# A change to a kernel

A Trainium2 kernel in raw Bass for eight cores. Each change is traced through the code before it is run; then its result is given, and at the end why.

## The inputs

From the reference program:

~~~python
kernel_name = 'mk_macaron_d1_jaxref_2048_9d6e54'
def setup_inputs(seed: int = 0):
    np.random.seed(seed)
    _w = jnp.asarray
    def _L0_attn_setup():
        import jax, jax.numpy as jnp
        import numpy as np
        EPS = 1.1920929e-07
        def _rms(x):
            return x * jax.lax.rsqrt(jnp.mean(x * x, axis=-1, keepdims=True) + EPS)
        key = jax.random.key(seed)
        k0, k1, k2, k3 = jax.random.split(key, 4)
        B, S, D, DFF = (4, 2048, 2048, 8192)
        x = jax.random.normal(k0, (B, S, D), dtype=jnp.float32)
        w_qkv = jax.random.normal(k1, (3 * D, D), dtype=jnp.float32) * 0.02
        w_swiglu = jax.random.normal(k2, (2 * DFF, D), dtype=jnp.float32) * 0.02
        w_out = jax.random.normal(k3, (D, DFF), dtype=jnp.float32) * 0.02
        return {'x': x, 'w_qkv': w_qkv, 'w_swiglu': w_swiglu, 'w_out': w_out}
    _L0_attn_in = _L0_attn_setup()
    def _L0_ffn_setup():
        import jax, jax.numpy as jnp
        import numpy as np
        NUM_EXPERTS_PER_TOK = 2
        key = jax.random.key(seed)
        k1, k2, k3, k4 = jax.random.split(key, 4)
        B, S, D, O, E = (4, 2048, 2048, 2048, 8)
        x = jax.random.normal(k1, (B, S, D), dtype=jnp.float32)
        gate_w = jax.random.normal(k2, (E, D), dtype=jnp.float32) * (1.0 / np.sqrt(D))
        expert_w = jax.random.normal(k3, (E, O, D), dtype=jnp.float32) * (1.0 / np.sqrt(D))
        expert_b = jax.random.normal(k4, (E, O), dtype=jnp.float32) * 0.01
        return {'x': x, 'gate_w': gate_w, 'expert_w': expert_w, 'expert_b': expert_b}
    _L0_ffn_in = _L0_ffn_setup()
    _d = {
        "L0_attn_x": _L0_attn_in["x"],
        "L0_attn_w_qkv": _L0_attn_in["w_qkv"],
        "L0_attn_w_swiglu": _L0_attn_in["w_swiglu"],
        "L0_attn_w_out": _L0_attn_in["w_out"],
        "L0_ffn_gate_w": _L0_ffn_in["gate_w"],
        "L0_ffn_expert_w": _L0_ffn_in["expert_w"],
        "L0_ffn_expert_b": _L0_ffn_in["expert_b"],
    }
    _x0 = _d["L0_attn_x"]
    _d["L0_attn_x"] = jax.random.normal(jax.random.fold_in(jax.random.key(seed), 1), (8, 2048, 2048), dtype=_x0.dtype)
    del _x0
    return _d
~~~

## The kernel

This version passes the check below. Parts that the changes do not touch are left out, as marked.

~~~python
import numpy as np
import ml_dtypes
import concourse.bass as bass
import concourse.mybir as mybir
from concourse.bass_utils import run_bass_kernel_spmd
from contextlib import ExitStack
F32 = mybir.dt.float32
BF16 = mybir.dt.bfloat16
I32 = mybir.dt.int32
AF = mybir.ActivationFunctionType
ALU = mybir.AluOpType
AX = mybir.AxisListType
S = 2048
DM = 2048
DFF = 8192
NE = 8
NT = S // 128
ND = DM // 128
HALF = S // 2
NTH = NT // 2
EPS_RMS = 1.1920929e-07
EPS_LN = 1e-5
N_CORES = 8
ROW_BYTES = 8192
SB_BASE = 20448
SB_LIMIT = 229344
NBLK = 39
NEVEN = 20
MINB = 1
NQ = 16
WROW = 32768 // NQ
SKIP = 1 << 20
CREV, CTHR, CTOK = 0, 8, 24
CPOS = CTOK + NT
CODD = CPOS + NBLK
CVTH = CODD + NBLK
CSLOT = CVTH + NBLK
CQ = CSLOT + NBLK
CPART = CQ + NQ
CP16 = CPART + 1
NCST = CP16 + 1
def route_constants():
    p = np.arange(128, dtype=np.float32)[:, None]
    cst = np.zeros((128, NCST), np.float32)
    cst[:, CREV:CREV + 8] = 8.0 - np.arange(8)
    cst[:, CTHR:CTHR + 16] = 128.0 * np.arange(16)
    cst[:, CTOK:CTOK + NT] = 128.0 * np.arange(NT) + p
    step = np.arange(NBLK)
    cst[:, CPOS:CPOS + NBLK] = np.where(step % 2 == 0, step // 2, -1 - step // 2)
    cst[:, CODD:CODD + NBLK] = step % 2
    cst[:, CVTH:CVTH + NBLK] = np.where(step % 2 == 0, 0, NEVEN)
    cst[:, CSLOT:CSLOT + NBLK] = step + float(NBLK) * p
    cst[:, CQ:CQ + NQ] = np.arange(NQ)
    cst[:, CPART:CPART + 1] = p
    cst[:, CP16:CP16 + 1] = float(NQ) * p
    tail = np.zeros((128, NBLK, 4), np.int32)
    tail[:, :, 0] = S + np.arange(128)[:, None]
    tail[:, :, 1] = np.array([-1.0], np.float32).view(np.int32)[0]
    return cst, tail.reshape(128, NBLK * 4)
class Sem:
    __slots__ = ("h", "n")
    def __init__(self, nc, name):
        self.h = nc.alloc_semaphore(name)
        self.n = 0
    def inc(self, instr, k=1):
        instr.then_inc(self.h, k)
        self.n += k
        return instr
def build_program():
    nc = bass.Bass("TRN2", target_bir_lowering=False)
    d = nc.dram_tensor
    x_in = d("x", [S, DM], F32, kind="ExternalInput").ap()
    wqkvT_p2 = d("wqkvT_p2", [48, 128, DM], F32, kind="ExternalInput").ap()
    wuT_blk = d("wuT_blk", [64, 128, DM], F32, kind="ExternalInput").ap()
    wgT_blk = d("wgT_blk", [64, 128, DM], F32, kind="ExternalInput").ap()
    wout_blk = d("wout_blk", [4, 4, 128, 16 * 512], F32, kind="ExternalInput").ap()
    gateT = d("gateT", [DM, NE], F32, kind="ExternalInput").ap()
    expb = d("expb", [NE, DM], F32, kind="ExternalInput").ap()
    wexp_dram = d("wexp_d", [NE * 128 * NQ, WROW], F32, kind="ExternalInput").ap()
    y_out = d("y", [S, DM], F32, kind="ExternalOutput").ap()
    xs = d("xs", [S, DM], F32, kind="Internal").ap()
    def xsp(row):
        return xs, row
    scr_r = d("scr_r", [2, NT, 128], F32, kind="Internal").ap()
    qkv_dram = d("qkvd", [3 * DM, S], F32, kind="Internal").ap()
    c_ident_bf = nc.inline_tensor(np.eye(128, dtype=ml_dtypes.bfloat16), "c_ib").ap()
    c_ident_f = nc.inline_tensor(np.eye(128, dtype=np.float32), "c_if").ap()
    c_eps = nc.inline_tensor(
        np.tile(np.array([[EPS_LN, EPS_RMS, 1e-6, 0.0]], dtype=np.float32), (128, 1)),
        "c_eps").ap()
    cst_np, tail_np = route_constants()
    c_cst = nc.inline_tensor(cst_np, "c_cst").ap()
    c_tail = nc.inline_tensor(tail_np, "c_tail").ap()
    c_tri = nc.inline_tensor(np.triu(np.ones((128, 128)), 1).astype(ml_dtypes.bfloat16), "c_tri").ap()
    def at(name, shape, dtype, offset):
        offset += SB_BASE
        per = int(np.prod(shape[1:])) * mybir.dt.size(dtype)
        assert offset + per <= SB_LIMIT, f"sbuf overflow {name}: {offset + per}"
        return nc.alloc_sbuf_tensor_at(name, list(shape), dtype, offset=offset)
    o = [0]
    def nxt(name, shape, dtype):
        per = int(np.prod(shape[1:])) * mybir.dt.size(dtype)
        off = (o[0] + 31) // 32 * 32
        t = at(name, shape, dtype, off)
        o[0] = off + per
        return t
    ident_bf = nxt("ident_bf", [128, 128], BF16)
    ident_f = nxt("ident_f", [128, 128], F32)
    ones1_f = nxt("ones1_f", [1, 128], F32)
    gateT_bf = nxt("gateT_bf", [128, ND * NE], BF16)
    expb_bf = nxt("expb_bf", [128, DM], BF16)
    tri_bf = nxt("tri_bf", [128, 128], BF16)
    ones_bf = nxt("ones_bf", [128, 128], BF16)
    cst = nxt("cst", [128, NCST], F32)
    zeros = nxt("zeros", [128, HALF], F32)
    ceps = nxt("ceps", [128, 4], F32)
    assert o[0] <= 12288, o[0]
    o[0] = 12288
    lnsc = nxt("lnsc", [128, 48], F32)
    rq_all = nxt("rq_all", [128, NT], F32)
    rk_all = nxt("rk_all", [128, NT], F32)
    rqkT = nxt("rqkT", [NT, 128], F32)
    ln_tm_off = (o[0] + 31) // 32 * 32
    ln_tm = nxt("ln_tm", [128, DM], BF16)
    o[0] += 8192
    rqh_row = at("rqh_row", [1, HALF], F32, ln_tm_off)
    rkh_row = at("rkh_row", [1, HALF], F32, ln_tm_off + 4096)
    stats_all = nxt("stats_all", [128, NT * 8 * 6], F32)
    rkb = nxt("rkb", [128, HALF], F32)
    assert o[0] <= 49152, o[0]
    R1, R2, R2B, R3 = 49152, 114688, 147456, 180224
    yT = at("yT", [128, ND * S], BF16, R1)
    lnT = at("lnT", [128, ND * S], BF16, R2)
    h_sg = at("h_sg", [128, 16 * HALF], BF16, R2)
    wob = [at(f"wob{i}", [128, 16 * 512], BF16, R2B + i * 16384) for i in range(2)]
    wst = [at(f"wst{i}", [128, ND * 128], BF16, R3 + i * 4096) for i in range(2)]
    at1 = at("at1", [128, HALF], F32, R3 + 8192)
    at2 = at("at2", [128, HALF], F32, R3 + 12288)
    at3 = at("at3", [128, HALF], F32, R3 + 16384)
    at4 = at("at4", [128, HALF], F32, R3 + 20480)
    rqb = at("rqb", [128, HALF], F32, R3 + 24576)
    silu_t = at("silu_t", [128, HALF], F32, ln_tm_off)
    tmpout = [at(f"tmpout{i}", [128, 512], F32, ln_tm_off + 4096 + i * 2048)
              for i in range(4)]
    qkv_sb = [at(f"qkvsb{i}", [128, DM], F32, R3 + 8192 + i * 8192) for i in range(2)]
    accq = at("accq", [128, DM], F32, R1)
    acck = at("acck", [128, DM], F32, R1 + 8192)
    sq_t = at("sq_t", [128, DM], F32, R1 + 16384)
    ones_col = at("ones_col", [128, 1], F32, R1 + 24576)
    sk_row = at("sk_row", [1, DM], F32, R1 + 24608)
    vstrip = [at(f"vstrip{i}", [128, 512], F32, ln_tm_off + 8192 + i * 2048)
              for i in range(2)]
    ctx = ExitStack()
    pb = [ctx.enter_context(nc.psum_tensor(f"pb{i}", [128, 512], F32)) for i in range(8)]
    def pbf(i):
        return pb[i][:].bitcast(BF16)
    sems = {}
    def S_(name):
        if name not in sems:
            sems[name] = Sem(nc, "s_" + name)
        return sems[name]
    s_x = S_("x")
    s_pe = S_("pe")
    s_ve = S_("ve")
    s_se = S_("se")
    s_ev = S_("ev")
    s_ev2 = S_("ev2")
    s_sp = S_("sp")
    s_ad = S_("ad")
    s_od = S_("od")
    s_slq = [S_("slq0"), S_("slq1"), S_("slq2"), S_("slq3")]
    s_xl2 = [S_("xl2a"), S_("xl2b"), S_("xl2c"), S_("xl2d")]
    spill_q = [[], [], [], []]
    spill_all = []
    last_tr = [None]
    s_rr = S_("rr")
    adp_sems = [S_("adp0"), S_("adp1"), S_("adp2"), S_("adp3")]
    wsets = {}
    for nm in ("A", "B", "C", "D"):
        wsets[nm] = {"ld": [S_("wl" + nm + "0"), S_("wl" + nm + "1")], "i": 0, "done": []}
    def w_stream(g, setname, buf_list, src_ap):
        ws = wsets[setname]
        i = ws["i"]
        buf = buf_list[i % 2]
        if ws.get("pre"):
            sem, val = ws["pre"].pop(0)
            g.wait_ge(sem.h, val)
        if i >= 2:
            sem, val = ws["done"][i - 2]
            g.wait_ge(sem.h, val)
        ws["ld"][i % 2].inc(g.dma_start(
            out=buf[:], in_=src_ap, max_dma_last_dim=ROW_BYTES), 16)
        ws["i"] = i + 1
        return buf
    def vedge(v, instr):
        s_ve.inc(instr)
        v.wait_ge(s_ve.h, s_ve.n)
    def sedge(e, instr):
        s_se.inc(instr)
        e.wait_ge(s_se.h, s_se.n)
    blk_ctx = nc.Block()
    blk = blk_ctx.__enter__()
    s_bar = S_("bar")
    bar_n = [0]
    def barrier():
        bar_n[0] += 1
        tgt = 5 * bar_n[0]
        for ename in ("sync", "tensor", "vector", "scalar", "gpsimd"):
            def _f(e, tgt=tgt):
                e.drain()
                e.nop().then_inc(s_bar.h, 1)
                e.wait_ge(s_bar.h, tgt)
            getattr(blk, ename)(_f)
    s_cg = S_("cg")
    @blk.vector
    def _(v):
        v.memset(ones1_f[:], 1.0)
        s_ve.inc(v.memset(zeros[:], 0.0))
        s_ve.inc(v.memset(expb_bf[:], 0.0))
        s_ve.inc(v.memset(ones_bf[:], 1.0))
    @blk.sync
    def _(sy):
        s_x.inc(sy.dma_start(out=ident_bf[:], in_=c_ident_bf[:]), 16)
        s_x.inc(sy.dma_start(out=ceps[:], in_=c_eps[:]), 16)
        s_x.inc(sy.dma_start(out=ident_f[:], in_=c_ident_f[:]), 16)
        s_x.inc(sy.dma_start(out=cst[:], in_=c_cst[:]), 16)
        s_x.inc(sy.dma_start(out=tri_bf[:], in_=c_tri[:]), 16)
        sy.wait_ge(s_x.h, s_x.n)
    @blk.gpsimd
    def _(g):
        s_cg.inc(g.dma_start(out=gateT_bf[:].rearrange("p (c e) -> p c e", e=NE),
                             in_=gateT.rearrange("(c p) e -> p c e", p=128)), 16)
        g.wait_ge(s_ve.h, 2)
        s_cg.inc(g.dma_start(out=expb_bf[0:NE, :], in_=expb), 16)
        g.wait_ge(s_cg.h, s_cg.n)
    barrier()
    s_lnt = S_("lnt")
    ln2_tm = [at(f"ln2tm{i}", [128, DM], BF16, R3 + i * 4096) for i in range(2)]
    a1f32 = [at(f"a1f{i}", [128, DM], F32, R3 + 8192 + i * 8192) for i in range(2)]
    def emit_ln_stats(srcs, sb, pre_wait=()):
        n = len(srcs)
        L = lnsc
        @blk.vector
        def _(v):
            for s_, n_ in pre_wait:
                v.wait_ge(s_.h, n_)
            for ci in range(n):
                for i in range(4):
                    ins = v.bn_stats(stats_all[:, (sb + ci) * 24 + i * 6:
                                               (sb + ci) * 24 + (i + 1) * 6],
                                     srcs[ci][:, i * 512:(i + 1) * 512])
            vedge(v, ins)
            for ci in range(n):
                ins = v.bn_aggr(L[:, 2 * (sb + ci):2 * (sb + ci) + 2],
                                stats_all[:, (sb + ci) * 24:(sb + ci) * 24 + 24])
            vedge(v, ins)
    def emit_ln_batch(srcs, dst_lnT, col_of, rms_fold, accum_rows=None,
                      sb=0, prev_tr=None, pre_wait=(), skip_stats=False,
                      src_ready=None):
        n = len(srcs)
        L = lnsc
        mean_str = L[:, 2 * sb:2 * (sb + n):2]
        var_str = L[:, 2 * sb + 1:2 * (sb + n):2]
        rsd = L[:, 16 + sb:16 + sb + n]
        scl = L[:, 24 + sb:24 + sb + n]
        bia = L[:, 32 + sb:32 + sb + n]
        tmp = L[:, 40 + sb:40 + sb + n]
        if not skip_stats:
            emit_ln_stats(srcs, sb, pre_wait=pre_wait)
        @blk.scalar
        def _(e):
            e.wait_ge(s_ve.h, s_ve.n)
            sedge(e, e.activation(rsd, var_str, AF.Ln, bias=ceps[:, 0:1]))
            sedge(e, e.activation(rsd, rsd, AF.Exp, scale=-0.5))
        if rms_fold:
            @blk.vector
            def _(v):
                v.wait_ge(s_se.h, s_se.n)
                vedge(v, v.tensor_tensor(tmp, rsd, rsd, op=ALU.mult))
                vedge(v, v.tensor_tensor(tmp, var_str, tmp, op=ALU.mult))
            @blk.scalar
            def _(e):
                e.wait_ge(s_ve.h, s_ve.n)
                sedge(e, e.activation(tmp, tmp, AF.Ln, bias=ceps[:, 1:2]))
                sedge(e, e.activation(tmp, tmp, AF.Exp, scale=-0.5))
        @blk.vector
        def _(v):
            v.wait_ge(s_se.h, s_se.n)
            if rms_fold:
                vedge(v, v.tensor_tensor(scl, rsd, tmp, op=ALU.mult))
            else:
                vedge(v, v.tensor_copy(scl, rsd))
            ins = v.scalar_tensor_tensor(bia, mean_str, -1.0, scl,
                                         op0=ALU.mult, op1=ALU.mult)
            vedge(v, ins)
        affine_se = [0] * n
        affine_ve = [0] * n
        sc_ready = s_ve.n
        ad_marks = [adp_sems[0].n, adp_sems[1].n]
        width = dst_lnT.shape[1] // ND
        def emit_affine(ci):
            @blk.scalar
            def _(e):
                e.wait_ge(s_ve.h, sc_ready)
                if src_ready is not None:
                    e.wait_ge(src_ready[ci][0].h, src_ready[ci][1])
                if ci >= 2:
                    e.wait_ge(s_pe.h, tr_done[ci - 2])
                elif prev_tr is not None:
                    e.wait_ge(s_pe.h, prev_tr[ci])
                ins = e.activation(ln2_tm[ci % 2][:], srcs[ci][:], AF.Identity,
                                   bias=L[:, 32 + sb + ci:33 + sb + ci],
                                   scale=L[:, 24 + sb + ci:25 + sb + ci])
                s_se.inc(ins)
            affine_se[ci] = s_se.n
            if accum_rows is not None:
                @blk.vector
                def _(v):
                    if src_ready is not None:
                        v.wait_ge(src_ready[ci][0].h, src_ready[ci][1])
                    v.wait_ge(adp_sems[ci % 2].h, ad_marks[ci % 2])
                    ins = v.tensor_scalar(a1f32[ci % 2][:], srcs[ci][:],
                                          L[:, 24 + sb + ci:25 + sb + ci],
                                          L[:, 32 + sb + ci:33 + sb + ci],
                                          op0=ALU.mult, op1=ALU.add)
                    vedge(v, ins)
            affine_ve[ci] = s_ve.n
        tr_done = [0] * n
        emit_affine(0)
        for ci in range(n):
            col = col_of(ci)
            @blk.tensor
            def _(t):
                t.wait_ge(s_se.h, affine_se[ci])
                t.wait_ge(s_lnt.h, s_lnt.n)
                for h8 in range(2):
                    bank = 6 + h8
                    for i in range(8):
                        dt = h8 * 8 + i
                        ins = t.transpose(pbf(bank)[:, i * 128:(i + 1) * 128],
                                          ln2_tm[ci % 2][:, dt * 128:(dt + 1) * 128],
                                          ident_bf[:])
                    s_pe.inc(ins)
            tr_done[ci] = s_pe.n
            if accum_rows is not None:
                @blk.gpsimd
                def _(g):
                    g.wait_ge(s_ve.h, affine_ve[ci])
                    tgt_, r_ = xsp(accum_rows + ci * 128)
                    ins = g.dma_start(out=tgt_[r_:r_ + 128, :],
                                      in_=a1f32[ci % 2][:], accum_op=ALU.add)
                    adp_sems[ci % 2].inc(ins, 16)
                ad_marks[ci % 2] = adp_sems[ci % 2].n
            if ci + 1 < n:
                emit_affine(ci + 1)
            @blk.vector
            def _(v):
                for h8 in range(2):
                    v.wait_ge(s_pe.h, tr_done[ci] - 1 + h8)
                    bank = 6 + h8
                    src = pbf(bank)[:, 0:1024].rearrange("p (b i) -> p b i", b=8)
                    dsts = dst_lnT[:].rearrange("p (dt w) -> p dt w", dt=ND)[
                        :, h8 * 8:(h8 + 1) * 8, col:col + 128]
                    ins = v.tensor_copy(dsts, src)
                s_lnt.inc(ins)
                v.wait_ge(s_lnt.h, s_lnt.n)
        emit_ln_batch.last_affine = list(zip(affine_se, affine_ve))
        return tr_done
    MOE = 12288
    W_OFF = MOE
    YSB_OFF = W_OFF + 131072
    XROW_OFF = YSB_OFF + 16384
    XGT_OFF = XROW_OFF + 3 * 4096
    SEL_OFF = XGT_OFF + 8192
    WIDX_OFF = SEL_OFF + NBLK * 256
    SM_OFF = WIDX_OFF + NBLK * NQ * 4
    wexp = [at(f"wexp{i}", [128, 32768], BF16, W_OFF + i * 65536) for i in range(2)]
    ysb = [at(f"ysb{i}", [128, DM], F32, YSB_OFF + i * 8192) for i in range(2)]
    xrow = [at(f"xrow{i}", [128, DM], BF16, XROW_OFF + i * 4096) for i in range(3)]
    xgT = [at(f"xgT{i}", [128, DM], BF16, XGT_OFF + i * 4096) for i in range(2)]
    selT = at("selT", [128, NBLK * 128], BF16, SEL_OFF)
    widx = at("widx", [128, NBLK * NQ], I32, WIDX_OFF)
    xst = [at(f"xst{i}", [128, DM], F32, YSB_OFF + i * 8192) for i in range(3)]
    lnTc = [at(f"lnTc{i}", [128, DM], BF16, XGT_OFF + i * 4096) for i in range(2)]
    lnc = [at(f"lnc{i}", [128, DM], BF16, SEL_OFF + i * 4096) for i in range(3)]
    lnd = d("lnd", [S + 128, DM], BF16, kind="Internal").ap()
    lst = d("lst", [128 * NBLK, 4], I32, kind="Internal").ap()
    sm = [SM_OFF]
    def small(name, n, dtype):
        t = at(name, [128, n], dtype, sm[0])
        sm[0] += (n * mybir.dt.size(dtype) + 31) // 32 * 32
        return t
    bst = [small(f"bst{i}", 24, F32) for i in range(2)]
    mv = small("mv", 2 * NT, F32)
    rs = small("rs", NT, F32)
    nbias = small("nbias", NT, F32)
    nmean = small("nmean", NT, F32)
    lg = small("lg", 128, F32)
    lg2 = small("lg2", 128, F32)
    eqm = small("eqm", 128, F32)
    oh1 = small("oh1", 128, F32)
    oh2 = small("oh2", 128, F32)
    mx1 = small("mx1", NT, F32)
    mx2 = small("mx2", NT, F32)
    fr1 = small("fr1", NT, F32)
    fr2 = small("fr2", NT, F32)
    gex = small("gex", NT, F32)
    gw1 = small("gw1", NT, F32)
    gw2 = small("gw2", NT, F32)
    hotb = small("hotb", 128, BF16)
    totc = small("totc", 128, F32)
    cumc = small("cumc", 128, F32)
    exc = small("exc", 128, F32)
    cnt = small("cnt", NE, F32)
    cmp16 = small("cmp16", 128, F32)
    nbk = small("nbk", NE, F32)
    bend = small("bend", NE, F32)
    offe = small("offe", NE, F32)
    slv = small("slv", 128, F32)
    slf = small("slf", 2 * NT, F32)
    sli = small("sli", 2 * NT, I32)
    cmpg = small("cmpg", NBLK * NE, F32)
    eob = small("eob", NBLK, F32)
    posb = small("posb", NBLK, F32)
    use_e = small("use_e", NBLK, F32)
    new_e = small("new_e", NBLK, F32)
    uend = small("uend", 1, F32)
    sblk = small("sblk", 2 * NT, F32)
    sodd = small("sodd", 2 * NT, F32)
    sloc = small("sloc", 2 * NT, F32)
    wbase = small("wbase", NBLK, F32)
    slq = small("slq", 2 * NT, I32)
    tails = small("tails", 4 * NT, F32)
    metas = small("metas", 4 * NBLK, F32)
    gateb = small("gateb", NBLK, F32)
    assert sm[0] + SB_BASE <= SB_LIMIT, sm[0]
    def v3(t, n, dtype=None):
        return t[:].rearrange("p (a b) -> p a b", b=n)
    def emit_moe(tag, src, dst):
        s_xl = [S_(f"{tag}xl{i}") for i in range(3)]
        s_sto = [S_(f"{tag}sto{i}") for i in range(3)]
        s_tail = S_(tag + "tail")
        s_stat = S_(tag + "stat")
        s_rs = S_(tag + "rs")
        s_ln = S_(tag + "ln")
        s_tp = S_(tag + "tp")
        s_tcp = S_(tag + "tcp")
        s_lg = S_(tag + "lg")
        s_d = S_(tag + "d")
        s_hot = S_(tag + "hot")
        s_gx = S_(tag + "gx")
        s_ge = S_(tag + "ge")
        s_pre = S_(tag + "pre")
        s_slot = S_(tag + "slot")
        s_route = S_(tag + "route")
        s_sc = S_(tag + "sc")
        s_lst = [S_(f"{tag}lst{i}") for i in range(3)]
        s_pad = S_(tag + "pad")
        s_met = S_(tag + "met")
        s_xr = [S_(f"{tag}xr{i}") for i in range(3)]
        s_bt = S_(tag + "bt")
        s_xg = S_(tag + "xg")
        s_mm = S_(tag + "mm")
        s_meta = S_(tag + "meta")
        s_ea = S_(tag + "ea")
        s_ed = S_(tag + "ed")
        s_sa = [S_(f"{tag}sa{i}") for i in range(2)]
        s_w01 = [S_(f"{tag}wp{i}") for i in range(4)] + [S_(f"{tag}wq{i}") for i in range(4)]
        s_w = [[S_(f"{tag}w{i}_{j}") for j in range(4)] for i in range(2)]
        def mm_count(b):
            return 4 * (b + 1)
        @blk.sync
        def _(sy):
            s_tail.inc(sy.dma_start(out=lst.rearrange("(p b) w -> p (b w)", p=128), in_=c_tail), 16)
            for c in range(NT):
                if c >= 3:
                    sy.wait_ge(s_ln.h, c - 2)
                    sy.wait_ge(s_sto[c % 3].h, 16 * (c // 3))
                s_xl[c % 3].inc(sy.dma_start(
                    out=xst[c % 3][:], in_=src[c * 128:(c + 1) * 128, :]), 16)
                if c >= 1:
                    sy.wait_ge(s_ln.h, c)
                    s_lst[(c - 1) % 3].inc(sy.dma_start(
                        out=lnd[(c - 1) * 128:c * 128, :], in_=lnc[(c - 1) % 3][:]), 16)
            sy.wait_ge(s_ln.h, NT)
            s_lst[(NT - 1) % 3].inc(sy.dma_start(
                out=lnd[S - 128:S, :], in_=lnc[(NT - 1) % 3][:]), 16)
            s_pad.inc(sy.dma_start(out=lnd[S:S + 128, :].bitcast(F32), in_=zeros[:]), 16)
            sy.wait_ge(s_sc.h, 16 * 2 * NT)
            s_met.inc(sy.dma_start(out=metas[:].bitcast(I32),
                                   in_=lst.rearrange("(p b) w -> p (b w)", p=128)), 16)
            for i in range(2):
                sy.wait_ge(s_sa[i].h, 16 * ((NBLK + 1 - i) // 2))
        @blk.scalar
        def _(e):
            for c in range(NT):
                e.wait_ge(s_xl[c % 3].h, 16 * (c // 3 + 1))
                s_sto[c % 3].inc(e.dma_start(
                    out=dst[c * 128:(c + 1) * 128, :], in_=xst[c % 3][:]), 16)
                e.wait_ge(s_stat.h, c + 1)
                s_rs.inc(e.activation(rs[:, c:c + 1], mv[:, 2 * c + 1:2 * c + 2], AF.Ln,
                                      bias=ceps[:, 0:1]))
                e.wait_ge(s_rs.h, s_rs.n)
                s_rs.inc(e.activation(rs[:, c:c + 1], rs[:, c:c + 1], AF.Exp, scale=-0.5))
                e.wait_ge(s_rs.h, s_rs.n)
                s_rs.inc(e.activation(nbias[:, c:c + 1], nmean[:, c:c + 1], AF.Copy,
                                      scale=rs[:, c:c + 1]))
                e.wait_ge(s_rs.h, s_rs.n)
                if c >= 3:
                    e.wait_ge(s_lst[c % 3].h, 16 * (c // 3))
                    e.wait_ge(s_tp.h, 2 * (c - 2))
                s_ln.inc(e.activation(lnc[c % 3][:], xst[c % 3][:],
                                      AF.Identity, bias=nbias[:, c:c + 1],
                                      scale=rs[:, c:c + 1]))
            e.wait_ge(s_gx.h, 1)
            s_ge.inc(e.activation(gex[:], gex[:], AF.Exp))
            for b in range(NBLK):
                for ot in range(2):
                    e.wait_ge(s_mm.h, 4 * b + ot + 1)
                    if b == 0 and ot == 0:
                        e.wait_ge(s_meta.h, 1)
                    if ot == 0:
                        if b >= 2:
                            e.wait_ge(s_sa[b % 2].h, 16 * (b // 2))
                    s_ea.inc(e.activation(ysb[b % 2][:, ot * 512:(ot + 1) * 512],
                                          pb[(4 * b + ot) % 6][:], AF.Copy,
                                          scale=gateb[:, b:b + 1]))
        @blk.tensor
        def _(t):
            def logits(c):
                t.wait_ge(s_tcp.h, 2 * (c + 1))
                for dt in range(ND):
                    ins = t.matmul(pb[5][:, c * 8:(c + 1) * 8],
                                   lnTc[c % 2][:, dt * 128:(dt + 1) * 128],
                                   gateT_bf[:, dt * 8:(dt + 1) * 8],
                                   start=(dt == 0), stop=(dt == ND - 1))
                s_lg_pe.inc(ins)
            s_lg_pe = S_(tag + "lgpe")
            for c in range(NT):
                t.wait_ge(s_ln.h, c + 1)
                if c >= 2:
                    t.wait_ge(s_tcp.h, 2 * (c - 1))
                for h in range(2):
                    for i in range(8):
                        dt = h * 8 + i
                        ins = t.transpose(pbf(2 * (c % 2) + h)[:, i * 128:(i + 1) * 128],
                                          lnc[c % 3][:, dt * 128:(dt + 1) * 128],
                                          ident_bf[:])
                    s_tp.inc(ins)
                if c >= 1:
                    logits(c - 1)
            logits(NT - 1)
            t.wait_ge(s_hot.h, 1)
            t.matmul(pb[4][:, 0:128], tri_bf[:], hotb[:], start=True, stop=True)
            s_pre.inc(t.matmul(pb[4][:, 128:256], ones_bf[:], hotb[:], start=True, stop=True))
            def block_transposes(b):
                t.wait_ge(s_xr[b % 3].h, 16 * (b // 3 + 1))
                if b >= 1:
                    t.wait_ge(s_xg.h, 2 * b)
                for h in range(2):
                    for i in range(8):
                        dt = h * 8 + i
                        ins = t.transpose(pbf(6 + h)[:, i * 128:(i + 1) * 128],
                                          xrow[b % 3][:, dt * 128:(dt + 1) * 128],
                                          ident_bf[:])
                    s_bt.inc(ins)
            block_transposes(0)
            t.wait_ge(s_route.h, 1)
            for b in range(NBLK):
                t.wait_ge(s_xg.h, 2 * (b + 1))
                wbuf = wexp[b % 2]
                for ot in range(4):
                    i = 4 * b + ot
                    if b < 2:
                        t.wait_ge(s_w01[4 * b + ot].h, 16)
                    else:
                        t.wait_ge(s_w[b % 2][ot].h, 4 * NQ * (b // 2))
                    if i >= 6:
                        bb, oo = divmod(i - 6, 4)
# ... lines 580 to 594 left out
        def _(v):
            def after(ins):
                s_d.inc(ins)
                v.wait_ge(s_d.h, s_d.n)
            def copy_chunk(c):
                for h in range(2):
                    v.wait_ge(s_tp.h, 2 * c + h + 1)
                    s_tcp.inc(v.tensor_copy(lnTc[c % 2][:, h * 1024:(h + 1) * 1024],
                                            pbf(2 * (c % 2) + h)[:, 0:1024]))
# ... lines 604 to 624 left out
            def bc(t):
                return t[:].unsqueeze(2).to_broadcast([128, NT, 8])
# ... lines 627 to 709 left out
            after(v.tensor_scalar(use_e[:], use_e[:], -float(SKIP), float(SKIP),
                                  op0=ALU.mult, op1=ALU.add))
            after(v.tensor_scalar(wbase[:], eob[:], 128.0 * NQ, cst[:, CP16:CP16 + 1],
                                  op0=ALU.mult, op1=ALU.add))
            after(v.tensor_tensor(use_e[:], use_e[:], wbase[:], op=ALU.add))
            s_route.inc(v.tensor_tensor(
                v3(widx, NQ), use_e[:].unsqueeze(2).to_broadcast([128, NBLK, NQ]),
                cst[:, CQ:CQ + NQ].unsqueeze(1).to_broadcast([128, NBLK, NQ]), op=ALU.add))
            v.wait_ge(s_met.h, 16)
            met_3 = v3(metas, 4)
# ... lines 720 to 746 left out
        def _(g):
            row_cap = g.to_reg(NBLK * 128 - 1)
            tok_cap = g.to_reg(S - 1)
            lnd_cap = g.to_reg(S + 127)
            wrow_cap = g.to_reg(NE * 128 * NQ - 1)
            tok_i = v3(metas, 4).bitcast(I32)
            g.wait_ge(s_ln.h, 6)
            for par, ex in ((0, 0), (1, NE - 1)):
                for q in range(4):
                    s_w01[4 * par + q].inc(g.dma_start(
                        out=wexp[par][:, q * 8192:(q + 1) * 8192],
                        in_=wexp_dram[ex * 128 * NQ:(ex + 1) * 128 * NQ, :].rearrange(
                            "(p q) w -> p (q w)", q=NQ)[:, q * 8192:(q + 1) * 8192],
                        max_dma_last_dim=ROW_BYTES), 16)
            g.wait_ge(s_slot.h, 1)
# ... lines 762 to 774 left out
            def gather_rows(b):
                if b >= 3:
                    g.wait_ge(s_bt.h, 2 * (b - 2))
                s_xr[b % 3].inc(g.indirect_dma_start(
                    out=xrow[b % 3][:], out_offset=None, in_=lnd,
                    in_offset=bass.IndirectOffsetOnAxis(ap=tok_i[:, b, 0:1], axis=0),
                    bounds_check=lnd_cap, oob_is_err=True), 16)
            def add_rows(b):
                g.wait_ge(s_ea.h, 2 * (b + 1))
                g.wait_ge(s_ed.h, 2 * (b + 1))
                if b >= 1:
                    g.wait_ge(s_sa[(b - 1) % 2].h, 16 * ((b - 1) // 2 + 1))
                s_sa[b % 2].inc(g.indirect_dma_start(
                    out=dst, out_offset=bass.IndirectOffsetOnAxis(ap=tok_i[:, b, 0:1], axis=0),
                    in_=ysb[b % 2][:], in_offset=None,
                    bounds_check=tok_cap, oob_is_err=False, compute_op=ALU.add), 16)
# ... lines 791 to 793 left out
            for b in range(NBLK):
                for ot in range(4):
                    g.wait_ge(s_mm.h, 4 * b + ot + 1)
                    if b + 2 < NBLK:
                        for q in range(ot * NQ // 4, (ot + 1) * NQ // 4):
                            col = (b + 2) * NQ + q
                            s_w[b % 2][ot].inc(g.indirect_dma_start(
                                out=wexp[b % 2][:, q * WROW:(q + 1) * WROW], out_offset=None,
# ... lines 802 to 859 left out
    def a3_chain(half, fc, v_in_at2=False):
        SUBW = 512
# ... lines 862 to 901 left out
        def _(v):
            for s in range(2):
                v.wait_ge(s_qld2[s].h, qld[s])
                m_d1[s] = mv(v.tensor_tensor(at1[:, cs[s]], at1[:, cs[s]],
                                             rkb[:, cs[s]], op=ALU.mult))
                m_d3[s] = mv(v.tensor_tensor(at3[:, cs[s]], at3[:, cs[s]],
                                             rqb[:, cs[s]], op=ALU.mult))
        @blk.scalar
        def _(e):
            for s in range(2):
                e.wait_ge(s_ve.h, m_d1[s])
                m_s1[s] = ms(e.activation(at1[:, cs[s]], at1[:, cs[s]], AF.Exp))
                e.wait_ge(s_ve.h, m_d3[s])
                mtmp = ms(e.activation(at3[:, cs[s]], at3[:, cs[s]], AF.Exp,
                                       scale=-1.0))
                e.wait_ge(s_se.h, mtmp)
                m_s3[s] = ms(e.activation(at3[:, cs[s]], at3[:, cs[s]],
                                          AF.Ln, bias=1.0))
# ... lines 920 to 939 left out
        def _(e):
            for s in range(2):
                e.wait_ge(s_ve.h, m_c4[s])
                m_s4[s] = ms(e.activation(at4[:, cs[s]], at4[:, cs[s]],
                                          AF.Ln, bias=ceps[:, 2:3]))
# ... lines 945 to 961 left out
        def _(e):
            for s in range(2):
                e.wait_ge(s_ve.h, m_d5[s])
                m_s5[s] = ms(e.activation(at3[:, cs[s]], at3[:, cs[s]],
                                          AF.Exp, scale=-1.0))
        @blk.vector
        def _(v):
            for s in range(2):
                v.wait_ge(s_se.h, m_s5[s])
                v.wait_ge(s_ve.h, m_c6[s])
                m_d7[s] = mv(v.tensor_tensor(
                    yT[:, fc * S + half * HALF + s * SUBW:
                       fc * S + half * HALF + (s + 1) * SUBW],
                    at1[:, cs[s]], at3[:, cs[s]], op=ALU.mult))
# ... lines 976 to 980 left out
        def _(sy):
            sy.wait_ge(s_rr.h, s_rr.n)
            flat0 = scr_r[0].rearrange("a b -> (a b)").unsqueeze(0)
            flat1 = scr_r[1].rearrange("a b -> (a b)").unsqueeze(0)
            sy.dma_start(out=rqh_row[:], in_=flat0[:, half * HALF:(half + 1) * HALF])\
                .then_inc(s_x.h, 16)
            s_x.n += 16
            sy.dma_start(out=rkh_row[:], in_=flat1[:, half * HALF:(half + 1) * HALF])\
                .then_inc(s_x.h, 16)
            s_x.n += 16
# ... lines 991 to 1006 left out
        def _(v):
            v.wait_ge(s_pe.h, s_pe.n)
            v.tensor_copy(rqb[:, 0:512], pb[0][:])
            v.tensor_copy(rqb[:, 512:1024], pb[1][:])
            v.tensor_copy(rkb[:, 0:512], pb[2][:])
            ins = v.tensor_copy(rkb[:, 512:1024], pb[3][:])
            s_ev.inc(ins)
            v.wait_ge(s_ev.h, s_ev.n)
# ... lines 1015 to 1022 left out
        def _(v):
            for sp_ in adp_sems:
                v.wait_ge(sp_.h, sp_.n)
            v.memset(accq[:], 0.0)
            v.memset(acck[:], 0.0)
            v.memset(ones_col[:], 1.0)
            v.memset(carry_kv, 0.0)
            vedge(v, v.memset(carry_w, 0.0))
        def qkv_chunk(i, jc, do_sq):
            @blk.gpsimd
            def _(g):
                w_stream(g, "C", wst, wqkvT_p2[jc])
# ... lines 1035 to 1059 left out
                def _(v):
                    v.wait_ge(s_qw[i % 2].h, s_qw[i % 2].n)
                    for ni in range(4):
                        v.wait_ge(s_pe.h, pe_b + ni + 1)
                        ins = v.tensor_copy(qkv_sb[i % 2][:, ni * 512:(ni + 1) * 512],
                                            pb[banks[ni]][:])
                        s_ev.inc(ins)
                    v.wait_ge(s_ev.h, s_ev.n)
                ev_t = s_ev.n
                @blk.sync
                def _(sy):
                    sy.wait_ge(s_ev.h, ev_t)
                    ins = sy.dma_start(out=qkv_dram[jc * 128:(jc + 1) * 128, :],
                                       in_=qkv_sb[i % 2][:])
                    s_qw[i % 2].inc(ins, 16)
                @blk.scalar
                def _(e):
                    e.wait_ge(s_ev.h, ev_t)
                    e.wait_ge(s_ve.h, s_ve.n)
                    sedge(e, e.activation(sq_t[:], qkv_sb[i % 2][:], AF.Square))
                @blk.vector
                def _(v):
                    v.wait_ge(s_se.h, s_se.n)
                    vedge(v, v.tensor_tensor(do_sq, do_sq, sq_t[:], op=ALU.add))
# ... lines 1084 to 1087 left out
                def _(e):
                    for s_, n_ in part1_qw:
                        e.wait_ge(s_.h, n_)
                    for ni in range(2):
                        e.wait_ge(s_ve.h, d6w[ni])
                        e.wait_ge(s_pe.h, pe_b + ni + 1)
                        ins = e.activation(at2[:, ni * 512:(ni + 1) * 512],
                                           pb[banks[ni]][:], AF.Copy)
                        s_ev2.inc(ins)
                        ev_at2[ni] = s_ev2.n
                @blk.scalar
                def _(e):
                    e.wait_ge(s_pe.h, pe_b + 3)
                    e.wait_ge(qw_now[0][0].h, qw_now[0][1])
                    ins = e.activation(vstrip[0][:], pb[banks[2]][:], AF.Copy)
                    s_ev2.inc(ins)
                ev2_t = s_ev2.n
                @blk.vector
                def _(v):
                    v.wait_ge(s_pe.h, pe_b + 4)
                    v.wait_ge(qw_now[1][0].h, qw_now[1][1])
                    ins = v.tensor_copy(vstrip[1][:], pb[banks[3]][:])
                    s_ev.inc(ins)
                ev_t = s_ev.n
                @blk.sync
                def _(sy):
                    sy.wait_ge(s_ev2.h, ev2_t)
                    sy.wait_ge(s_ev.h, ev_t)
                    ins = sy.dma_start(
                        out=qkv_dram[jc * 128:(jc + 1) * 128, HALF:HALF + 512],
                        in_=vstrip[0][:])
                    s_qw[0].inc(ins, 16)
                    ins = sy.dma_start(
                        out=qkv_dram[jc * 128:(jc + 1) * 128, HALF + 512:S],
                        in_=vstrip[1][:])
                    s_qw[1].inc(ins, 16)
# ... lines 1124 to 1135 left out
        def _(t):
            t.wait_ge(s_ve.h, s_ve.n)
            t.wait_ge(s_ev.h, s_ev.n)
            t.wait_ge(s_ev2.h, s_ev2.n)
            t.wait_ge(s_se.h, s_se.n)
            for w_, acc in ((0, accq), (1, acck)):
                for ni in range(4):
                    ins = t.matmul(pb[w_ * 4 + ni][0:1, :], ones_col[:],
                                   acc[:, ni * 512:(ni + 1) * 512],
                                   start=True, stop=True)
                    s_pe.inc(ins)
# ... lines 1147 to 1162 left out
        def _(sy):
            sy.wait_ge(s_se.h, se_t)
            sy.dma_start(out=scr_r[0].rearrange("b c -> (b c)").unsqueeze(0),
                         in_=sq_t[0:1, 0:DM]).then_inc(s_rr.h, 16)
            s_rr.n += 16
            ins = sy.dma_start(out=scr_r[1].rearrange("b c -> (b c)").unsqueeze(0),
                               in_=sk_row[0:1, 0:DM])
            s_rr.inc(ins, 16)
# ... lines 1171 to 1182 left out
    def emit_a3h1_hook(mi):
        a3_chain(1, mi)
        if mi == ND - 1:
            a3_done_ve[1] = s_ve.n
            yT_ready_ve[1] = s_ve.n
# ... lines 1188 to 1198 left out
        def flush_one():
            if pending:
                pending.pop(0)()
# ... lines 1202 to 1214 left out
                        def _(g):
                            w_stream(g, "C", wst,
                                     src_blk[m])
# ... lines 1218 to 1248 left out
                    def _(e):
                        e.wait_ge(s_pe.h, pe_g)
                        e.wait_ge(s_swh.h, swh_base + mi)
                        e.activation(silu_t[:, 0:512], pb[bg[0]][:], AF.Silu)
                        sedge(e, e.activation(silu_t[:, 512:1024], pb[bg[1]][:], AF.Silu))
                    @blk.vector
                    def _(v):
                        v.wait_ge(s_se.h, s_se.n)
                        v.wait_ge(s_pe.h, pe_u)
                        col = mi * HALF
                        v.tensor_tensor(h_sg[:, col:col + 512], pb[bu[0]][:],
                                        silu_t[:, 0:512], op=ALU.mult)
                        ins = v.tensor_tensor(h_sg[:, col + 512:col + 1024], pb[bu[1]][:],
                                              silu_t[:, 512:1024], op=ALU.mult)
                        s_swh.inc(ins)
                        v.wait_ge(s_swh.h, s_swh.n)
# ... lines 1265 to 1269 left out
                    def _(g):
                        if nD_blocks[0] < 2:
                            for sp_ in s_qw:
                                g.wait_ge(sp_.h, sp_.n)
                            g.wait_ge(s_ve.h, a3_done_ve[0])
                        nD_blocks[0] += 1
                        w_stream(g, "D", wob,
                                 wout_blk[sg, oq])
# ... lines 1278 to 1306 left out
                    def _(v):
                        for tc in range(NTH):
                            j = tc % 4
                            v.wait_ge(s_pe.h, pe_base + tc + 1)
                            if j in tm_need:
                                p_, cnt = tm_need[j]
                                v.wait_ge(s_adp[p_].h, cnt * 16)
                            ins = v.tensor_copy(tmpout[j][:], pb[6 + tc % 2][:])
                            s_opv.inc(ins)
                            planned[j] += 1
                            tm_need[j] = (j, planned[j])
                    def mk_accum(opv_base=opv_base, half=half, sg=sg, oq=oq):
                        def emit():
                            @blk.gpsimd
                            def _(g):
                                for tc in range(NTH):
                                    g.wait_ge(s_opv.h, opv_base + tc + 1)
                                    tgt_, r_ = xsp(half * HALF + tc * 128)
                                    ins = g.dma_start(
                                        out=tgt_[r_:r_ + 128,
                                                 oq * 512:(oq + 1) * 512],
                                        in_=tmpout[tc % 4][:], accum_op=ALU.add)
                                    s_adp[tc % 4].inc(ins, 16)
# ... lines 1330 to 1339 left out
    def _(sy):
        for s_ in adp_sems:
            sy.wait_ge(s_.h, s_.n)
# ... lines 1343 to 1347 left out
def np_split_inputs(inputs):
# ... lines 1349 to 1355 left out
    def col_tiles(w, n):
        k = w.shape[1] // 128
        return np.ascontiguousarray(
            w.reshape(n, 128, k, 128).transpose(0, 3, 2, 1)).reshape(n, 128, k * 128)
    shared = {
# ... lines 1361 to 1367 left out
        "wexp_d": np.ascontiguousarray(
            exp_w.reshape(NE, 4, 512, 16, 128).transpose(0, 4, 1, 3, 2)).reshape(NE * 128 * NQ, WROW),
    }
    return [dict(shared, x=np.ascontiguousarray(x[c])) for c in range(N_CORES)]
def kernel(**inputs):
    in_maps = np_split_inputs(inputs)
    nc = build_program()
    res = run_bass_kernel_spmd(nc, in_maps, core_ids=list(range(N_CORES)))
    return np.stack([np.asarray(r["y"], dtype=np.float32) for r in res.results], axis=0)
~~~

## The check

Each version is built for the chip and then run in the instruction-level simulator with its race detector on. The run must end, and the outputs must be finite and agree with the reference within bounds. A version can fail by a data race, a semaphore race, a deadlock, NaN or inf, wrong values, a read of memory that it has not written, or a refusal by the build. The simulator fills memory that was never written with NaN and refuses most reads of bytes that still belong to an earlier tile. The race detector takes semaphore waits and drains, with what follows from them, as order. Queue order serves between TensorE's matmuls and transposes, except in the row-tile case below; on another engine it does not order a compute instruction's write after an earlier compute instruction's read, whatever the distance. It also counts as data races, when nothing orders them, two engines on one PSUM bank and 32-partition quadrant, reads included; two matmuls from different row tiles of one tiling mode into one bank and quadrant; and two Pool instructions in which different Q7 cores both read or both write the same 16 partitions, the cores being counted from each operand's start partition. A wait on an engine's compute instruction covers its earlier compute instructions. Most reads of SBUF or PSUM bytes last written under another tensor's name are refused, padding included.

## Change 1, to the kernel above

~~~diff
--- before.py
+++ after.py
@@ -27,7 +27,7 @@
 NBLK = 39
 NEVEN = 20
 MINB = 1
-NQ = 16
+NQ = 4
 WROW = 32768 // NQ
 SKIP = 1 << 20
 CREV, CTHR, CTOK = 0, 8, 24
@@ -373,7 +373,7 @@
     XGT_OFF = XROW_OFF + 3 * 4096
     SEL_OFF = XGT_OFF + 8192
     WIDX_OFF = SEL_OFF + NBLK * 256
-    SM_OFF = WIDX_OFF + NBLK * NQ * 4
+    SM_OFF = (WIDX_OFF + NBLK * NQ * 4 + 31) // 32 * 32
     wexp = [at(f"wexp{i}", [128, 32768], BF16, W_OFF + i * 65536) for i in range(2)]
     ysb = [at(f"ysb{i}", [128, DM], F32, YSB_OFF + i * 8192) for i in range(2)]
     xrow = [at(f"xrow{i}", [128, DM], BF16, XROW_OFF + i * 4096) for i in range(3)]
~~~

### Trace

1. The diff, hunk by hunk.
   - `NQ = 4`: changes `WROW` (2048 to 8192), the columns of `cst` from `CQ` on, the factor in `CP16`, the shape of `wexp_d`, the width of `widx`, the trips of the weight loads, and the `4 * NQ * (b // 2)` wait.
   - `SM_OFF`: now rounded up to 32. Every `small` tile moves with it: `bst`, `mv`, `rs`, `nbias`, `nmean`, `lg` and the rest.

2. Constants. `CPOS` = 40, `CODD` = 79, `CVTH` = 118, `CSLOT` = 157, `CQ` = 196, `CPART` = 200, `CP16` = 201, `NCST` = 202. `cst` is loaded whole from an array built with the same names. `CP16` holds 4p, and `wbase` is `eob * 512 + 4p`, matching the host reshape to `(NE * 128 * NQ, WROW)`, four rows per partition. `wrow_cap` = 4095 follows. This closes on the shared names.

3. Weight semaphores. For each `ot`, `range(ot * NQ // 4, (ot + 1) * NQ // 4)` gives q = ot, one DMA. Assuming the increment of 16 that the old total implies (four DMAs, 64 = 4*16), one DMA gives 16. TensorE waits for `4 * NQ * (b // 2)`: at b=2 it is 16, at b=38 it is 304 after 19 loads. The count agrees. The slice `q * WROW:(q + 1) * WROW` is 8192 columns, the same quarter as `s_w01`'s preload.

4. Offsets in bytes. `W_OFF` 12288, `YSB_OFF` 143360, `XROW_OFF` 159744, `XGT_OFF` 172032, `SEL_OFF` 180224, `WIDX_OFF` 180224 + 9984 = 190208. `widx` is now 39*4*4 = 624 bytes, ending at 190832, so `SM_OFF` = 190848. Before it was 190208 + 2496 = 192704. The top of the space drops, so the limit is not in question.

5. Does anything else lie over the area that shrank? `lnc` is placed at `SEL_OFF + i * 4096` for three buffers. `lnc[2]` covers 188416 to 192512. The old `SM_OFF` of 192704 cleared it by 192 bytes; the new 190848 is 1664 bytes inside. The overlap holds `bst0` (190848), `bst1` (190944), `mv` (191040), `rs` (191168), `nbias` (191232), `nmean` (191296), `lg` (191360), `lg2` (191872) and the first 128 bytes of `eqm` (192384). `at` checks only the limit, so the build accepts the alias.

6. Are the aliased users ordered? Chunks 0 and 1 use `lnc[0]` and `lnc[1]`, outside the overlap. At c=2 ScalarE writes `lnc[2]`, elements 1216 to 2047 of which lie on the `small` tiles. That activation waits for `s_xl[2]`, `s_stat` >= 3 and its own `s_rs`; the `s_lst` and `s_tp` waits begin at c=3.

7. VectorE's statistics for chunk 3 write `bst`, `mv[6:8]` and `nmean[3]` in the same bytes. Their code is left out, but the data comes from load 3. Sync issues that load after `s_ln` >= 2 (the store of `lnc[1]` in trip c=2), then `s_ln` >= 1 and `s_sto[0]` >= 16. None of these is the c=2 activation, which makes `s_ln` = 3. So on the printed waits, ScalarE's write of `lnc[2]` and VectorE's statistics of chunk 3 are unordered.

8. Could a left-out `copy_chunk(2)` before those statistics order them through `s_tp`? That would place them after TensorE's read of `lnc[2]`. The store `out=lnd[(c - 1) * 128:c * 128, :], in_=lnc[(c - 1) % 3][:]` for chunk 2 remains: sync issues it after load 3, upon `s_ln` >= 3, and its completion is `s_lst[2]`. The printed waiter on that is ScalarE's c=5 trip. VectorE would be writing bytes that this DMA is still reading. ScalarE's own writes to `rs[:, 3:4]` and `nbias[:, 3:4]` also fall on the source of that DMA: at c=3 ScalarE waits only `s_lst[0]`, and not before the `rs` writes. That part is printed in full and is a race whatever VectorE does.

9. The same bytes give later trouble: TensorE may transpose `lnc[2]` after `rs[:, 3:4]` was written there, reading another name's bytes or wrong values, and c=5 wipes `mv` again. Those reads come after the conflicting writes of steps 7 and 8.

10. Weighing: the quarter loads and indices are sound. The fault is the shrinking `widx`, which had covered the tail of `lnc[2]`. The unordered pair at chunks 2 and 3 exists on every schedule, since ScalarE's `rs` write for chunk 3 is never ordered after the store DMA's read. A refused read of foreign bytes is the close second, depending on timing. The forecast is a data race in the first layer-norm pass of the MoE part.

Verdict before the run: it fails with a data race (chance of passing: 4 in 100).

### Result

The version failed with a data race.

~~~text
RaceCondition: Single-core race (core 0)
WRITE(bst1_158) without proper synchronization with prior op WRITE(lnc2_156) which is Activation instruction #15, but this WRITE is only synchronized with Activation instructions through #10.
Prior Instruction I-315 : ACT Activation out=[dt.bfloat16@lnc2_156_set:[[2048, 128], [1, 2048]]] in=[dt.float32@xst2_151_set:[[2048, 128], [1, 2048]], dt.float32@nbias_161_set+2:[[16, 128], [1, 1]], dt.float32@rs_160_set+2:[[16, 128], [1, 1]], 0] func=ActivationFunctionType.Identity  update:S[s_fln]++1
Current Instruction I-4968 : DVE BNStats out=[dt.float32@bst1_158_set:[[24, 128], [1, 6]]] in=[dt.float32@xst0_149_set:[[2048, 128], [1, 512]]] 
~~~

## Trying a fix

Steps 5 to 7 found it: ScalarE's chunk 2 write of `lnc2` is #15, while VectorE's chunk 3 write of `bst1`, fed by `xst0`, knows ScalarE only through #10. `SM_OFF` must clear both `widx` and `lnc[2]`; separating the bytes also covers `rs`, `nbias` and the store.

~~~diff
--- before.py
+++ after.py
@@ -374,5 +374,5 @@
     SEL_OFF = XGT_OFF + 8192
     WIDX_OFF = SEL_OFF + NBLK * 256
-    SM_OFF = (WIDX_OFF + NBLK * NQ * 4 + 31) // 32 * 32
+    SM_OFF = (max(WIDX_OFF + NBLK * NQ * 4, SEL_OFF + 3 * 4096) + 31) // 32 * 32
     wexp = [at(f"wexp{i}", [128, 32768], BF16, W_OFF + i * 65536) for i in range(2)]
     ysb = [at(f"ysb{i}", [128, DM], F32, YSB_OFF + i * 8192) for i in range(2)]
~~~

`SM_OFF` becomes 192512, exactly the end of `lnc[2]`, and still 192 bytes below the passing kernel's 192704, so the space total holds. `widx` ends at 190832 and overlaps `lnc[2]` as it did before. The weight counts give 16 per quarter load. The remaining risk is a left-out line that fixes sixteen rows per partition, or a limit on gathered rows of 8192 floats; both seem unlikely. Chance of passing: 90 in 100.

The patched version passed the check.

The pass confirms that moving `SM_OFF` to the end of `lnc[2]` cures the fault; the patched version was not run on a chip. No wait is added and `NQ = 4` stays. It gives up 1664 bytes of the space that the smaller `widx` had freed. The forecast's 16 per quarter load assumed a left-out increment, which the pass supports but does not print.

## Why change 1 failed

The rule, from the check's text, is that only semaphore waits and drains, with what follows from them, order two engines. In the passing kernel distinct bytes protected these lines instead: with `NQ = 16`, `widx` took 2496 bytes and kept the `small` tiles past `lnc[2]`.

A chip would be exposed too: the Trainium skill's architecture page calls unsynchronised concurrent access to the same memory a real hazard, and corrupted statistics or rows could follow (not run).

The trace in hindsight. Steps 4, 5 and 7 decided it; step 7 names the reported pair.

Step 8 is false in "at c=3 ScalarE waits only `s_lst[0]`": it also waits for `s_xl[0]` >= 32, `s_stat` >= 4, its own `s_rs` and `s_tp` >= 2. Since `s_stat` passes through left-out VectorE code, "a race whatever VectorE does" does not follow from printed lines.

Step 10 rests its certainty on that `rs` pair; the message reports step 7's pair. Step 3's increment of 16 and step 8's `copy_chunk(2)` order rested on left-out lines. Step 9 is false in "Those reads come after the conflicting writes": TensorE's transpose of `lnc[2]` at c=2 waits for `s_ln` >= 3 and `s_tcp` >= 2, and no printed wait places it after the chunk 3 writes. The second faults of steps 8 and 9 are gone there, because no `small` tile overlaps `lnc[2]`.

To carry over. When a change shrinks a buffer in a hand-placed SBUF layout, and later offsets derive from its size, recompute the end of every tile aliased over that region, since `at` checks only the limit.
